# PSUM bank assignment for the expert-score, weight-transpose and output tiles, and the semaphores of the weight-folding prologue

A Trainium2 kernel in raw Bass, reviewed for correctness before it was run.

## The reference

~~~python
import numpy as np
import jax
import jax.numpy as jnp
def _softmax(x, axis=-1):
    return jax.nn.softmax(x, axis=axis)
def _gelu(x):
    return jax.nn.gelu(x, approximate=True)
def _silu(x):
    return jax.nn.silu(x)
def _sigmoid(x):
    return jax.nn.sigmoid(x)
def _layernorm(x, axis=-1, eps=1e-05):
    m = jnp.mean(x, axis=axis, keepdims=True)
    v = jnp.var(x, axis=axis, keepdims=True)
    return (x - m) / jnp.sqrt(v + eps)
def _scatter_add(tgt, idx, src, axis=0):
    return tgt.at[idx].add(src)
def _segment_sum(src, seg, n):
    return jax.ops.segment_sum(src, seg, n)
kernel_name = 'mk_adj_ffn_d1_adj_r2_a2baca'
def setup_inputs(seed: int=0):
    np.random.seed(seed)
    _w = jnp.asarray
    def _rec_inputs():
        import jax
        import jax.numpy as jnp
        _gk = jax.random.key(seed)
        x = -0.0002928 + 1 * jax.random.normal(jax.random.fold_in(_gk, 1), (3327, 256), jnp.float32)
        _a = jax.random.bernoulli(jax.random.fold_in(_gk, 2), 0.00240457, (3327, 3327))
        adj = _a.astype(jnp.int32)
        return (x, adj)
    x, adj = _rec_inputs()
    def _L0_gnn_setup():
        import jax, jax.numpy as jnp
        import numpy as np
        N, D_IN, D_OUT = (4096, 256, 256)
        key = jax.random.key(seed)
        ks = jax.random.split(key, 8)
        scale_in = 1.0 / np.sqrt(D_IN)
        scale_cat = 1.0 / np.sqrt(2 * D_OUT)
        return {'x': jax.random.normal(ks[0], (N, D_IN), dtype=jnp.float32), 'adj': jax.random.randint(ks[1], (N, N), 0, 2, dtype=jnp.int32), 'W_self': jax.random.uniform(ks[2], (D_IN, D_OUT), jnp.float32, -scale_in, scale_in), 'b_self': jax.random.uniform(ks[3], (D_OUT,), jnp.float32, -scale_in, scale_in), 'W_nb': jax.random.uniform(ks[4], (D_IN, D_OUT), jnp.float32, -scale_in, scale_in), 'b_nb': jax.random.uniform(ks[5], (D_OUT,), jnp.float32, -scale_in, scale_in), 'W_comb': jax.random.uniform(ks[6], (2 * D_OUT, D_OUT), jnp.float32, -scale_cat, scale_cat), 'b_comb': jax.random.uniform(ks[7], (D_OUT,), jnp.float32, -scale_cat, scale_cat)}
    _L0_gnn_all = _L0_gnn_setup()
    _L0_gnn_in = {k: v for k, v in _L0_gnn_all.items() if k in ('W_self', 'b_self', 'W_nb', 'b_nb', 'W_comb', 'b_comb')}
    del _L0_gnn_all
    def _L0_ffn_setup():
        import jax, jax.numpy as jnp
        import numpy as np
        N_DIM = 256
        HEADS = 8
        NUM_EXPERTS = 32768
        NUM_KEYS = 128
        DIM_KEY = 128
        TOPK = 16
        SCALE = 0.02
        key = jax.random.key(seed)
        k0, k1, k2, k3, k4 = jax.random.split(key, 5)
        x = jax.random.normal(k0, (1, 1024, N_DIM), dtype=jnp.float32)
        W_q = jax.random.normal(k1, (N_DIM, 2 * HEADS * DIM_KEY), dtype=jnp.float32) * SCALE
        keys = jax.random.normal(k2, (HEADS, NUM_KEYS, 2, DIM_KEY), dtype=jnp.float32) * SCALE
        down_embed = jax.random.normal(k3, (NUM_EXPERTS, N_DIM), dtype=jnp.float32) * SCALE
        up_embed = jax.random.normal(k4, (NUM_EXPERTS, N_DIM), dtype=jnp.float32) * SCALE
        return {'x': x, 'W_q': W_q, 'keys': keys, 'down_embed': down_embed, 'up_embed': up_embed}
    _L0_ffn_all = _L0_ffn_setup()
    _L0_ffn_in = {k: v for k, v in _L0_ffn_all.items() if k in ('W_q', 'keys', 'down_embed', 'up_embed')}
    del _L0_ffn_all
    return {'x': x, 'adj': adj, 'L0_gnn_W_self': _L0_gnn_in['W_self'], 'L0_gnn_b_self': _L0_gnn_in['b_self'], 'L0_gnn_W_nb': _L0_gnn_in['W_nb'], 'L0_gnn_b_nb': _L0_gnn_in['b_nb'], 'L0_gnn_W_comb': _L0_gnn_in['W_comb'], 'L0_gnn_b_comb': _L0_gnn_in['b_comb'], 'L0_ffn_W_q': _L0_ffn_in['W_q'], 'L0_ffn_keys': _L0_ffn_in['keys'], 'L0_ffn_down_embed': _L0_ffn_in['down_embed'], 'L0_ffn_up_embed': _L0_ffn_in['up_embed']}
def reference(x, adj, L0_gnn_W_self, L0_gnn_b_self, L0_gnn_W_nb, L0_gnn_b_nb, L0_gnn_W_comb, L0_gnn_b_comb, L0_ffn_W_q, L0_ffn_keys, L0_ffn_down_embed, L0_ffn_up_embed):
    import jax
    import jax.numpy as jnp
    def _L0_gnn_ref(x, adj, W_self, b_self, W_nb, b_nb, W_comb, b_comb):
        import jax, jax.numpy as jnp
        import numpy as np
        N, D_IN, D_OUT = (4096, 256, 256)
        mask = (adj > 0).astype(x.dtype)
        deg = jnp.sum(mask, axis=1, keepdims=True)
        agg = mask @ x / jnp.maximum(deg, 1.0)
        self_f = x @ W_self + b_self
        nb_f = agg @ W_nb + b_nb
        combined = jnp.concatenate([self_f, nb_f], axis=-1)
        out = combined @ W_comb + b_comb
        return jax.nn.relu(out)
    def _L0_ffn_ref(x, W_q, keys, down_embed, up_embed):
        import jax, jax.numpy as jnp
        import numpy as np
        N_DIM = 256
        HEADS = 8
        NUM_EXPERTS = 32768
        NUM_KEYS = 128
        DIM_KEY = 128
        TOPK = 16
        SCALE = 0.02
        b, n, d = x.shape
        q = (x @ W_q).reshape(b, n, 2, HEADS, DIM_KEY).transpose(2, 0, 1, 3, 4)
        sim = jnp.einsum('pbnhd,hkpd->pbnhk', q, keys)
        sx, ix = jax.lax.top_k(sim[0], TOPK)
        sy, iy = jax.lax.top_k(sim[1], TOPK)
        all_scores = (sx[..., :, None] + sy[..., None, :]).reshape(b, n, HEADS, TOPK * TOPK)
        scores, pk_idx = jax.lax.top_k(all_scores, TOPK)
        w_down = down_embed[pk_idx]
        w_up = up_embed[pk_idx]
        h = jnp.einsum('bnd,bnhkd->bnhk', x, w_down)
        h = jax.nn.gelu(h, approximate=False)
        h = jax.nn.softmax(scores, axis=-1) * h
        return jnp.einsum('bnhk,bnhkd->bnd', h, w_up)
    x = x + _L0_gnn_ref(_layernorm(x, axis=-1), adj, L0_gnn_W_self, L0_gnn_b_self, L0_gnn_W_nb, L0_gnn_b_nb, L0_gnn_W_comb, L0_gnn_b_comb)
    x = x + _L0_ffn_ref(_layernorm(x, axis=-1)[None], L0_ffn_W_q, L0_ffn_keys, L0_ffn_down_embed, L0_ffn_up_embed)[0]
    return x
_drawn_inputs = setup_inputs
def setup_inputs(seed=0):
    import zlib
    import numpy as np
    out = dict(_drawn_inputs(seed))
    spreads = {}
    factors = {'L0_gnn_b_self': 6.226,
     'L0_gnn_b_nb': 5.268,
     'L0_gnn_b_comb': 3.171,
     'L0_ffn_W_q': 8.0,
     'L0_ffn_keys': 8.0,
     'L0_ffn_down_embed': 8.0,
     'L0_ffn_up_embed': 8.0}
    for name, (base, spread) in spreads.items():
        noise = np.random.default_rng([zlib.crc32(name.encode()), seed]).standard_normal(out[name].shape)
        drawn = base * np.exp(spread * noise) if base else spread * noise
        out[name] = jnp.asarray(drawn.astype(out[name].dtype))
    for name, factor in factors.items():
        out[name] = (out[name] * factor).astype(out[name].dtype)
    return out
~~~

## The kernel before

This version failed with a data race:

~~~text
PsumBankConflict: PSUM bank conflict (core 0): Activation READ(sim_ps0) and the earlier PE WRITE(sim_ps0) both use PSUM bank 4, partitions 0-31, and nothing orders them: the earlier instruction is PE instruction #24 and engine Activation is only synchronized with PE instructions through #16. Two engines may not access one 2048-byte PSUM bank within the same 32-partition quadrant at the same time, reads included and whether or not their bytes overlap (here partitions 0-127 on PE and 0-127 on Activation): the bank is one single-ported RAM per partition and the hardware does not arbitrate. On trn2 the NEFF runs to completion and NRT reports TRAINIUM_NC_ERROR_TYPE_PSUM_COLLISION (NRT_EXEC_COMPLETED_WITH_ERR, code 1004), a colliding read can return corrupted data and a colliding Activation or DVE write is mostly dropped; measured for every pairing of a PE write, an Activation read or write and a DVE read or write in one block, clean across quadrants and across banks. Order the two with a semaphore wait, or put them on different banks. (neuron-cc's scheduler fences such pairs, in a pass concourse does not run; Tile serializes the accesses to each PSUM bank.)
Prior Instruction I-2864 :  PE Matmult out=[dt.float32@sim_ps0_set+384:[[512, 128], [1, 128]]] in=[dt.float32@x1_set+4992:[[6656, 128], [1, 128]], dt.float32@x1_set+1792:[[6656, 128], [1, 128]]] start_tensor_calc=True stop_tensor_calc=True tile_size=(128, 128) tile_position=(0, 0)  update:S[folded]++1
[cut]
~~~

~~~python
from contextlib import ExitStack
import numpy as np
import concourse.bass as bass
from concourse import mybir
from concourse.alu_op_type import AluOpType as ALU
ACT = mybir.ActivationFunctionType
AX = mybir.AxisListType
F32, F16, BF16, I32 = mybir.dt.float32, mybir.dt.float16, mybir.dt.bfloat16, mybir.dt.int32
P = 128
D = 256
KD = D // P
HEADS, KEYS, TOPK = 8, 128, 16
EPS = 1e-5
UP = 2048.0
TAKEN = -(2.0 ** 127)
RECTS = [(0, 1, 16), (1, 1, 8), (2, 2, 5), (4, 4, 3), (8, 8, 1)]
SLOTS = [(i0 + a) * TOPK + b for i0, ni, nj in RECTS for a in range(ni) for b in range(nj)]
S = len(SLOTS)
assert all(i * TOPK + j in SLOTS for i in range(TOPK) for j in range(TOPK) if (i + 1) * (j + 1) <= TOPK)
def graph_and_experts(nc, x, adj_t, wself_t, wnb_t, wcomb, bcols, bcomb, wq_t, keys_t, down_t, up, out):
    N = x.shape[0]
    T = (N + P - 1) // P
    LAST = N - (T - 1) * P
    CA = 20
    PH = 2 * HEADS
    assert T % 2 == 0
    with ExitStack() as ctx:
        def sb(name, shape, dt=F32):
            return ctx.enter_context(nc.sbuf_tensor(name, shape, dt))
        def psum(name, shape, dt=F32):
            return ctx.enter_context(nc.psum_tensor(name, shape, dt))
        def sem(name):
            return ctx.enter_context(nc.semaphore(name))
        xs = sb("xs", [P, T, D])
        hi = sb("hi", [P, T, D + 2], F16)
        lo = sb("lo", [P, T, D], F16)
        x1 = sb("x1", [P, T, D])
        wsim = sb("wsim", [P, KD, PH * KEYS])
        wab = sb("wab", [P, 4, D])
        cvec = sb("cvec", [1, D])
        up_row = sb("up_row", [1, P])
        down_sb = sb("down_sb", [P, KD, S])
        up_sb = sb("up_sb", [S, D])
        ident = sb("ident", [P, P])
        neg_half = sb("neg_half", [P, T])
        eps = sb("eps", [P, T])
        gelu_all = sb("gelu_all", [P, T, S])
        wn_in = sb("wn_in", [P, KD, D])
        b_in = sb("b_in", [P, 4])
        bc_in = sb("bc_in", [1, D])
        x1_flat = x1[:].rearrange("p t d -> p (t d)")
        wq_in = x1_flat[:, 0:PH * D].rearrange("p (q d) -> p q d", q=PH)
        keys_in = x1_flat[:, PH * D:PH * (D + KEYS)].rearrange("p (q k) -> p q k", q=PH)
        ws_in = x1_flat[:, PH * (D + KEYS):PH * (D + KEYS) + KD * D].rearrange("p (k d) -> p k d", k=KD)
        wc_in = gelu_all[:].rearrange("p t s -> p (t s)")[:, 0:4 * D].rearrange("p (k d) -> p k d", k=4)
        st6 = sb("st6", [P, T, 6])
        mv = sb("mv", [P, T, 2])
        rs0 = sb("rs0", [P, T])
        rs1 = sb("rs1", [P, T])
        rs2 = sb("rs2", [P, T])
        raw = sb("raw", [P, 2, T, P], I32)
        inv = sb("inv", [P, CA, P], BF16)
        mask = sb("mask", [P, 2, T, P], F16)
        deg1 = sb("deg1", [P, 2])
        rdeg = sb("rdeg", [P, 2])
        aggn = sb("aggn", [P, D])
        xs_cur = sb("xs_cur", [P, 2, D])
        x_cur = sb("x_cur", [P, 2, D])
        lhs4 = sb("lhs4", [P, 4, P])
        r1 = sb("r1", [P, D])
        st6b = sb("st6b", [P, 6])
        mvb = sb("mvb", [P, 2])
        veps = sb("veps", [P, 1])
        rstd = sb("rstd", [P, 1])
        x2 = sb("x2", [P, D])
        x2t = sb("x2t", [P, KD, P])
        sim_sb = sb("sim_sb", [P, 2, PH, KEYS])
        hpair = sb("hpair", [P, 2, S])
        rest = sb("rest", [P, 4, KEYS])
        s16 = sb("s16", [P, 2, 2, HEADS, TOPK])
        cand = sb("cand", [P, 2, HEADS, S])
        m8 = sb("m8", [P, HEADS, 8])
        m8b = sb("m8b", [P, HEADS, 8])
        rem1 = sb("rem1", [P, HEADS, S])
        rem2 = sb("rem2", [P, HEADS, S])
        below = sb("below", [P, HEADS, S])
        e1 = sb("e1", [P, HEADS, S])
        sel = sb("sel", [P, HEADS, S])
        zsum = sb("zsum", [P, HEADS])
        zrec = sb("zrec", [P, HEADS])
        prob = sb("prob", [P, HEADS, S])
        half4 = sb("half4", [P, 4, S])
        half2 = sb("half2", [P, 2, S])
        coef = sb("coef", [P, S])
        w = sb("w", [P, S])
        wt = sb("wt", [S, P])
        out_sb = sb("out_sb", [P, 2, D])
        agg_ps = [psum(f"agg_ps{b}", [P, 512]) for b in range(2)]
        tp_ps = psum("tp_ps", [P, 4, P])
        mix_ps = psum("mix_ps", [P, 512])
        ob_ps, h_ps, wt_ps = mix_ps[:, 0:D], mix_ps[:, D:D + S], mix_ps[0:S, 320:320 + P]
        sim_ps = [psum(f"sim_ps{b}", [P, 4, KEYS]) for b in range(2)]
        tp2_ps = psum("tp2_ps", [P, 512])
        up_ps = psum("up_ps", [P, 512])
        x_in = [sem(f"x_in{q}") for q in range(2)]
        fold_in, small_in, expert_in = sem("fold_in"), sem("small_in"), sem("expert_in")
        filled, ident_ready, zeroed = sem("filled"), sem("ident_ready"), sem("zeroed")
        stat_steps, stats_x, rstd_x = sem("stat_steps"), sem("stats_x"), sem("rstd_x")
        scale_x, xs_ready, hi_ready, lo_ready = sem("scale_x"), sem("xs_ready"), sem("hi_ready"), sem("lo_ready")
        folded, fold_kept = sem("folded"), sem("fold_kept")
        raw_loaded, xs_loaded, x_loaded, stored = sem("raw_loaded"), sem("xs_loaded"), sem("x_loaded"), sem("stored")
        inv_ready, mask_act, mask_pool = sem("inv_ready"), sem("mask_act"), sem("mask_pool")
        agg_done, deg_step, rdeg_ready, aggn_ready = sem("agg_done"), sem("deg_step"), sem("rdeg_ready"), sem("aggn_ready")
        tp_done, lhs_ready, ob_done, r1_ready, x1_ready = (
            sem("tp_done"), sem("lhs_ready"), sem("ob_done"), sem("r1_ready"), sem("x1_ready"))
        st_step, mv_ready, veps_step, rstd_ready, x2_ready = (
            sem("st_step"), sem("mv_ready"), sem("veps_step"), sem("rstd_ready"), sem("x2_ready"))
        tp2_done, x2t_ready, sim_done, sim_ready, h_done, h_ready, gelu_ready = (
            sem("tp2_done"), sem("x2t_ready"), sem("sim_done"), sem("sim_ready"), sem("h_done"), sem("h_ready"),
            sem("gelu_ready"))
        ranked, cand_ready, below_ready, e1_ready, sel_ready, z_step, zrec_ready = (
            sem("ranked"), sem("cand_ready"), sem("below_ready"), sem("e1_ready"), sem("sel_ready"), sem("z_step"),
            sem("zrec_ready"))
        steps = [sem("steps_even"), sem("steps_odd")]
        pool_step, w_ready, wt_done, wt_ready, up_done, out_ready = (
            sem("pool_step"), sem("w_ready"), sem("wt_done"), sem("wt_ready"), sem("up_done"), sem("out_ready"))
        apart_dve, apart_act, apart_pool, apart_pe = sem("apart_dve"), sem("apart_act"), sem("apart_pool"), sem("apart_pe")
        def wait_apart(eng, s, value, own):
            eng.wait_ge(s, value)
            eng.sem_inc(own, 1)
        def tiles_loop(eng, first, last, offsets, step):
            lo_i = 2 - min(offsets) + (-min(offsets)) % 2
            n2 = (T - 1 - max(offsets) - lo_i + 1) // 2
            for i in range(first, lo_i):
                step(i, i % 2, lambda off, i=i: 0 <= i + off < T)
            with eng.Fori(lo_i // 2, lo_i // 2 + n2) as pair:
                step(pair * 2, 0, lambda off: True)
                step(pair * 2 + 1, 1, lambda off: True)
            for i in range(lo_i + 2 * n2, last + 1):
                step(i, i % 2, lambda off, i=i: 0 <= i + off < T)
        def at_least(eng, s, value):
            if type(value) is not int or value > 0:
                eng.wait_ge(s, value)
        block = ctx.enter_context(nc.Block())
        @block.sync
        def _(sp):
            half = T // 2
            sp.dma_start(xs[:, 0:half, :], x[0:half * P, :].rearrange("(t p) d -> p t d", p=P)).then_inc(x_in[0], 16)
            sp.dma_start(xs[:, half:T - 1, :],
                         x[half * P:(T - 1) * P, :].rearrange("(t p) d -> p t d", p=P)).then_inc(x_in[1], 16)
            sp.wait_ge(zeroed, 1)
            sp.dma_start(xs[0:LAST, T - 1, :], x[(T - 1) * P:N, :]).then_inc(x_in[1], 16)
            def load_raw(t, b):
                at_least(sp, inv_ready, t - 1)
                at_least(sp, mask_pool, t - 1)
                sp.dma_start(raw[:, b], adj_t[bass.ds(t, 1)].rearrange("o p c i -> (o p) c i")).then_inc(raw_loaded, 16)
            def load_cur(t, b):
                if type(t) is int and t == 0:
                    sp.wait_ge(lo_ready, 2)
                at_least(sp, tp_done, t - 1)
                at_least(sp, x1_ready, t - 1)
                sp.dma_start(xs_cur[:, b], xs[:, bass.ds(t, 1), :].rearrange("p o d -> p (o d)")).then_inc(xs_loaded, 16)
                rows = LAST if type(t) is int and t == T - 1 else P
                sp.dma_start(x_cur[0:rows, b], x[bass.ds(t * P, rows), :]).then_inc(x_loaded, 16)
            def store(t, b):
                sp.wait_ge(out_ready, t + 1)
                rows = LAST if type(t) is int and t == T - 1 else P
                sp.dma_start(out[bass.ds(t * P, rows), :], out_sb[0:rows, b]).then_inc(stored, 16)
            def step(i, b, live):
                if live(4):
                    load_raw(i + 4, b)
                if live(2):
                    load_cur(i + 2, b)
                if live(-3):
                    store(i - 3, 1 - b)
            tiles_loop(sp, -4, T + 2, (-3, 4), step)
            sp.wait_ge(stored, 16 * T)
        @block.gpsimd
        def _(pool):
            pool.memset(ident[:], 0.0).then_inc(filled, 1)
            pool.memset(neg_half[:], -0.5).then_inc(filled, 1)
            pool.memset(eps[:], EPS).then_inc(filled, 1)
            pool.memset(up_row[:], UP).then_inc(filled, 1)
            pool.memset(hi[:, :, D:D + 2], 1.0).then_inc(filled, 1)
            pool.memset(x_cur[:], 0.0).then_inc(filled, 1)
            pool.wait_ge(filled, 6)
            pool.affine_select(out=ident[:], in_=ident[:], compare_op=ALU.not_equal, fill=1.0, base=0,
                               pattern=[[-1, P]], channel_multiplier=1).then_inc(ident_ready, 1)
            half = T // 2
            for q in range(2):
                r = slice(q * half, (q + 1) * half)
                pool.wait_ge(stats_x, (q + 1) * half)
                pool.tensor_tensor(rs0[:, r], mv[:, r, 1], eps[:, r], ALU.add).then_inc(rstd_x, 1)
                pool.wait_ge(rstd_x, 2 * q + 1)
                pool.tensor_tensor(rs1[:, r], rs0[:, r], neg_half[:, r], ALU.pow).then_inc(rstd_x, 1)
            pool.wait_ge(hi_ready, 2)
            pool.tensor_tensor(lo[:, half:T], xs[:, half:T], hi[:, half:T, 0:D], ALU.subtract).then_inc(lo_ready, 1)
            def pairs(t, b):
                wait_apart(pool, ranked, 4 * t + 4, apart_pool)
                slot = 0
                for i0, ni, nj in RECTS:
                    o = cand[:, b, :, slot:slot + ni * nj].rearrange("p h (i j) -> p h i j", j=nj)
                    sx = s16[:, b, 0, :, i0:i0 + ni].rearrange("p h (i o) -> p h i o", o=1)
                    sy = s16[:, b, 1, :, 0:nj].rearrange("p h (o j) -> p h o j", o=1)
                    last = pool.tensor_tensor(o, sx.to_broadcast([P, HEADS, ni, nj]),
                                              sy.to_broadcast([P, HEADS, ni, nj]), ALU.add)
                    slot += ni * nj
                last.then_inc(cand_ready, 1)
                wait_apart(pool, cand_ready, t + 1, apart_pool)
                at_least(pool, e1_ready, t)
                pool.tensor_tensor(below[:], cand[:, b], cand[:, b, :, 0:1].to_broadcast([P, HEADS, S]),
                                   ALU.subtract).then_inc(below_ready, 1)
            def weigh(t, b):
                wait_apart(pool, zrec_ready, t + 1, apart_pool)
                pool.tensor_tensor(prob[:], sel[:],
                                   zrec[:].rearrange("p (h o) -> p h o", o=1).to_broadcast([P, HEADS, S]),
                                   ALU.mult).then_inc(pool_step, 1)
                wait_apart(pool, pool_step, 4 * t + 1, apart_pool)
                pool.tensor_tensor(half4[:], prob[:, 0:4], prob[:, 4:8], ALU.add).then_inc(pool_step, 1)
                wait_apart(pool, pool_step, 4 * t + 2, apart_pool)
                pool.tensor_tensor(half2[:], half4[:, 0:2], half4[:, 2:4], ALU.add).then_inc(pool_step, 1)
                wait_apart(pool, pool_step, 4 * t + 3, apart_pool)
                pool.tensor_tensor(coef[:], half2[:, 0], half2[:, 1], ALU.add).then_inc(pool_step, 1)
                wait_apart(pool, pool_step, 4 * t + 4, apart_pool)
                if type(t) is not int or t > 0:
                    wait_apart(pool, wt_done, t, apart_pool)
                wait_apart(pool, gelu_ready, t + 2 - b, apart_pool)
                pool.tensor_tensor(w[:], coef[:], gelu_all[:, bass.ds(t, 1), :].rearrange("p o s -> p (o s)"),
                                   ALU.mult).then_inc(w_ready, 1)
            def residual(t, b):
                wait_apart(pool, r1_ready, t + 1, apart_pool)
                wait_apart(pool, x_loaded, 16 * t + 16, apart_pool)
                pool.tensor_tensor(x1[:, bass.ds(t, 1), :].rearrange("p o d -> p (o d)"), r1[:], x_cur[:, b],
                                   ALU.add).then_inc(x1_ready, 1)
            def rstd_of(t):
                wait_apart(pool, mv_ready, t + 1, apart_pool)
                pool.tensor_tensor(veps[:], mvb[:, 1:2], eps[:, 0:1], ALU.add).then_inc(veps_step, 1)
                wait_apart(pool, veps_step, t + 1, apart_pool)
                pool.tensor_tensor(rstd[:], veps[:], neg_half[:, 0:1], ALU.pow).then_inc(rstd_ready, 1)
            def mask_part(t, b):
                wait_apart(pool, raw_loaded, 16 * t + 16, apart_pool)
                if type(t) is not int or t > 1:
                    wait_apart(pool, agg_done, t - 1, apart_pool)
                pool.tensor_scalar(mask[:, b, CA:T], raw[:, b, CA:T], 1.0, 0.0, ALU.min,
                                   ALU.max).then_inc(mask_pool, 1)
            def step(i, b, live):
                if live(-1):
                    pairs(i - 1, 1 - b)
                if live(-2):
                    weigh(i - 2, b)
                if live(1):
                    residual(i + 1, 1 - b)
                    rstd_of(i + 1)
                if live(3):
                    mask_part(i + 3, 1 - b)
            tiles_loop(pool, -3, T + 1, (-2, 3), step)
        @block.scalar
        def _(act):
            act.dma_start(wc_in, wcomb.rearrange("(c p) d -> p c d", p=P)).then_inc(small_in, 16)
            act.dma_start(wn_in[:], wnb_t.rearrange("(c p) d -> p c d", p=P)).then_inc(small_in, 16)
            act.dma_start(ws_in, wself_t.rearrange("(c p) d -> p c d", p=P)).then_inc(small_in, 16)
            act.dma_start(b_in[:], bcols).then_inc(small_in, 16)
            act.dma_start(bc_in[:], bcomb).then_inc(small_in, 16)
            act.dma_start(wq_in, wq_t).then_inc(fold_in, 16)
            act.dma_start(keys_in, keys_t).then_inc(fold_in, 16)
            act.dma_start(down_sb[:], down_t.rearrange("(c p) s -> p c s", p=P)).then_inc(expert_in, 16)
            act.dma_start(up_sb[:], up).then_inc(expert_in, 16)
            act.wait_ge(folded, 1)
            act.copy(wab[:, 0:2], tp_ps[:].rearrange("p (a b) k -> p a (b k)", a=2)).then_inc(fold_kept, 1)
            act.wait_ge(folded, 2)
            act.copy(wab[:, 2:4], tp2_ps[:].rearrange("p (a d) -> p a d", a=2)).then_inc(fold_kept, 1)
            for n in range(8):
                act.wait_ge(folded, 4 + n)
                act.copy(wsim[:, n % 2, (n // 2) * 512:(n // 2 + 1) * 512],
                         sim_ps[n % 2][:].rearrange("p a k -> p (a k)")).then_inc(fold_kept, 1)
            half = T // 2
            for q in range(2):
                act.wait_ge(xs_ready, (q + 1) * half)
                act.copy(hi[:, q * half:(q + 1) * half, 0:D], xs[:, q * half:(q + 1) * half]).then_inc(hi_ready, 1)
            def mask_inv(t, b, r):
                if r == 0:
                    act.wait_ge(raw_loaded, 16 * t + 16)
                    at_least(act, mask_act, t)
                act.activation(inv[:], raw[:, b, 0:CA], ACT.Relu, bias=1.0, scale=-1.0).then_inc(inv_ready, 1)
            def mask_of(t, b):
                act.wait_ge(inv_ready, t + 1)
                at_least(act, agg_done, t - 1)
                act.activation(mask[:, b, 0:CA], inv[:], ACT.Relu, bias=1.0, scale=-1.0).then_inc(mask_act, 1)
            def mean(t, b):
                act.wait_ge(rdeg_ready, t + 1)
                act.activation(aggn[:], agg_ps[b][:, 0:D], ACT.Copy, scale=rdeg[:, b:b + 1]).then_inc(aggn_ready, 1)
            def keep_lhs(t):
                act.wait_ge(tp_done, t + 1)
                act.copy(lhs4[:], tp_ps[:]).then_inc(lhs_ready, 1)
            def relu(t):
                act.wait_ge(ob_done, t + 1)
                at_least(act, x1_ready, t)
                act.activation(r1[:], ob_ps, ACT.Relu, scale=1.0 / UP).then_inc(r1_ready, 1)
            def keep_x2t(t):
                act.wait_ge(tp2_done, t + 1)
                act.copy(x2t[:].rearrange("p k n -> p (k n)"), tp2_ps[:, 0:D]).then_inc(x2t_ready, 1)
            def keep_sim(t, b, g):
                act.wait_ge(sim_done, 4 * t + g + 1)
                at_least(act, ranked, 4 * t - 4)
                act.copy(sim_sb[:, b, 4 * g:4 * g + 4], sim_ps[g % 2][:]).then_inc(sim_ready, 1)
            def keep_h(t, b):
                act.wait_ge(h_done, t + 1)
                act.copy(hpair[:, b], h_ps).then_inc(h_ready, 1)
            def gelu_two(t):
                wait_apart(act, h_ready, t + 2, apart_act)
                act.activation(gelu_all[:, bass.ds(t, 2), :], hpair[:], ACT.Gelu).then_inc(gelu_ready, 2)
            def exp(t):
                act.wait_ge(below_ready, t + 1)
                at_least(act, sel_ready, t)
                act.activation(e1[:], below[:], ACT.Exp).then_inc(e1_ready, 1)
            def keep_wt(t):
                act.wait_ge(wt_done, t + 1)
                act.copy(wt[:], wt_ps).then_inc(wt_ready, 1)
            def step(i, b, live):
                if live(1):
                    mean(i + 1, 1 - b)
                if b and live(0):
                    gelu_two(i - 1)
                if live(1):
                    keep_lhs(i + 1)
                if live(-1):
                    exp(i - 1)
                if live(3):
                    mask_inv(i + 3, 1 - b, 0)
                if live(1):
                    relu(i + 1)
                if live(3):
                    mask_of(i + 3, 1 - b)
                if live(-2):
                    keep_wt(i - 2)
                if live(1):
                    keep_x2t(i + 1)
                    for g in range(4):
                        keep_sim(i + 1, 1 - b, g)
                    keep_h(i + 1, 1 - b)
            tiles_loop(act, -3, T + 1, (-2, 3), step)
        @block.vector
        def _(dve):
            half = T // 2
            dve.memset(xs[:, T - 1, :], 0.0).then_inc(zeroed, 1)
            for q in range(2):
                dve.wait_ge(x_in[q], 16 * (q + 1))
                for t in range(q * half, (q + 1) * half):
                    dve.bn_stats(st6[:, t], xs[:, t]).then_inc(stat_steps, 1)
                for t in range(q * half, (q + 1) * half):
                    dve.wait_ge(stat_steps, t + 1)
                    dve.bn_aggr(mv[:, t], st6[:, t]).then_inc(stats_x, 1)
                r = slice(q * half, (q + 1) * half)
                dve.wait_ge(rstd_x, 2 * q + 2)
                dve.tensor_scalar(rs2[:, r], rs1[:, r], UP, None, ALU.mult).then_inc(scale_x, 1)
                dve.wait_ge(scale_x, q + 1)
                for t in range(q * half, (q + 1) * half):
                    dve.tensor_scalar(xs[:, t], xs[:, t], mv[:, t, 0:1], rs2[:, t:t + 1], ALU.subtract,
                                      ALU.mult).then_inc(xs_ready, 1)
            dve.wait_ge(folded, 3)
            dve.wait_ge(small_in, 80)
            dve.tensor_tensor(cvec[:], up_ps[0:1, 0:D], bc_in[:], ALU.add).then_inc(fold_kept, 1)
            dve.wait_ge(hi_ready, 1)
            dve.tensor_tensor(lo[:, 0:half], xs[:, 0:half], hi[:, 0:half, 0:D], ALU.subtract).then_inc(lo_ready, 1)
            def degree(t, b):
                dve.wait_ge(agg_done, t + 1)
                dve.tensor_scalar(deg1[:, b:b + 1], agg_ps[b][:, D:D + 1], 1.0, None, ALU.max).then_inc(deg_step, 1)
                dve.wait_ge(deg_step, t + 1)
                dve.reciprocal(rdeg[:, b:b + 1], deg1[:, b:b + 1]).then_inc(rdeg_ready, 1)
            count = [0, 0]
            def signal(ins, b):
                count[b] += 1
                ins.then_inc(steps[b], 1)
                return count[b]
            def rank(t, b, sb_, g):
                wait_apart(dve, sim_ready, 4 * t + g + 1, apart_dve)
                if type(t) is not int or t > 1:
                    wait_apart(dve, cand_ready, t - 1, apart_dve)
                rows = range(4 * g, 4 * g + 4)
                top = [s16[:, b, q // HEADS, q % HEADS] for q in rows]
                done = [signal(dve.max(top[k][:, 0:8], sim_sb[:, b, q]), sb_) for k, q in enumerate(rows)]
                for k, q in enumerate(rows):
                    dve.wait_ge(steps[sb_], done[k])
                    done[k] = signal(dve.match_replace(rest[:, k], top[k][:, 0:8], sim_sb[:, b, q], TAKEN), sb_)
                for k in range(4):
                    dve.wait_ge(steps[sb_], done[k])
                    last = dve.max(top[k][:, 8:16], rest[:, k])
                    if k < 3:
                        signal(last, sb_)
                last.then_inc(ranked, 1)
            def take(t, b, sb_):
                wait_apart(dve, cand_ready, t + 1, apart_dve)
                for h0 in (0, 4):
                    hs = range(h0, h0 + 4)
                    n = {h: signal(dve.max(m8[:, h], cand[:, b, h]), sb_) for h in hs}
                    for h in hs:
                        dve.wait_ge(steps[sb_], n[h])
                        n[h] = signal(dve.match_replace(rem1[:, h], m8[:, h], cand[:, b, h], TAKEN), sb_)
                    for h in hs:
                        dve.wait_ge(steps[sb_], n[h])
                        n[h] = signal(dve.max(m8b[:, h], rem1[:, h]), sb_)
                    for h in hs:
                        dve.wait_ge(steps[sb_], n[h])
                        n[h] = signal(dve.match_replace(rem2[:, h], m8b[:, h], rem1[:, h], TAKEN), sb_)
                dve.wait_ge(steps[sb_], n[HEADS - 1])
            def select(t):
                dve.wait_ge(e1_ready, t + 1)
                at_least(dve, w_ready, t)
                dve.scalar_tensor_tensor(out=sel[:], in0=rem2[:], scalar=TAKEN, in1=e1[:], op0=ALU.is_equal,
                                         op1=ALU.mult).then_inc(sel_ready, 1)
            def norm(t):
                dve.wait_ge(sel_ready, t + 1)
                dve.tensor_reduce(zsum[:], sel[:], AX.X, ALU.add).then_inc(z_step, 1)
                dve.wait_ge(z_step, t + 1)
                dve.reciprocal(zrec[:], zsum[:]).then_inc(zrec_ready, 1)
            def stats(t):
                wait_apart(dve, x1_ready, t + 1, apart_dve)
                dve.bn_stats(st6b[:], x1[:, bass.ds(t, 1), :].rearrange("p o d -> p (o d)")).then_inc(st_step, 1)
                wait_apart(dve, st_step, t + 1, apart_dve)
                dve.bn_aggr(mvb[:], st6b[:]).then_inc(mv_ready, 1)
            def normalise(t):
                dve.wait_ge(rstd_ready, t + 1)
                at_least(dve, tp2_done, t)
                dve.tensor_scalar(x2[:], x1[:, bass.ds(t, 1), :].rearrange("p o d -> p (o d)"), mvb[:, 0:1], rstd[:],
                                  ALU.subtract, ALU.mult).then_inc(x2_ready, 1)
            def finish(t, b):
                dve.wait_ge(up_done, t + 1)
                if type(t) is not int or t > 1:
                    dve.wait_ge(stored, 16 * t - 16)
                dve.tensor_tensor(out_sb[:, b], up_ps[:, 0:D], x1[:, bass.ds(t, 1), :].rearrange("p o d -> p (o d)"),
                                  ALU.add).then_inc(out_ready, 1)
            def step(i, b, live):
                if count[1 - b]:
                    dve.wait_ge(steps[1 - b], count[1 - b])
                    dve.sem_clear(steps[1 - b])
                count[1 - b] = 0
                count[b] = 0
                if live(1):
                    degree(i + 1, 1 - b)
                if live(0):
                    for g in range(3):
                        rank(i, b, b, g)
                if live(1):
                    stats(i + 1)
                if live(0):
                    rank(i, b, b, 3)
                if live(1):
                    normalise(i + 1)
                if live(-1):
                    take(i - 1, 1 - b, b)
                    select(i - 1)
                    norm(i - 1)
                if live(-2):
                    finish(i - 2, b)
            tiles_loop(dve, -1, T + 1, (-2, 1), step)
        @block.tensor
        def _(pe):
            pe.wait_ge(small_in, 80)
            for dst, src, c0 in ((tp_ps[:].rearrange("p (a b) k -> p a (b k)", a=2), wn_in, 2),
                                 (tp2_ps[:].rearrange("p (a d) -> p a d", a=2), ws_in, 0)):
                for m in range(KD):
                    for k in range(KD):
                        mm = pe.matmul(dst[:, m], src[:, k, m * P:(m + 1) * P], wc_in[:, c0 + k], start=(k == 0),
                                       stop=(k == KD - 1))
                mm.then_inc(folded, 1)
            for c in range(4):
                mm = pe.matmul(up_ps[0:1, 0:D], b_in[:, c:c + 1], wc_in[:, c], start=(c == 0), stop=(c == 3))
            mm.then_inc(folded, 1)
            pe.wait_ge(fold_in, 32)
            for n in range(8):
                if n > 1:
                    pe.wait_ge(fold_kept, n + 1)
                for a in range(4):
                    q = 4 * (n // 2) + a
                    mm = pe.matmul(sim_ps[n % 2][:, a], wq_in[:, q, (n % 2) * P:(n % 2 + 1) * P], keys_in[:, q],
                                   start=True, stop=True)
                mm.then_inc(folded, 1)
            pe.wait_ge(fold_kept, 11)
            pe.wait_ge(ident_ready, 1)
            pe.wait_ge(expert_in, 32)
            def aggregate(t, b, c0, c1):
                if c0 == 0:
                    pe.wait_ge(mask_act, t + 1)
                    pe.wait_ge(mask_pool, t + 1)
                    at_least(pe, aggn_ready, t - 1)
                for c in range(c0, c1):
                    if c == 0 and type(t) is int and t == 0:
                        pe.wait_ge(hi_ready, 2)
                        pe.wait_ge(lo_ready, 2)
                    if c > 0:
                        pe.matmul(agg_ps[b][:, 0:D], mask[:, b, c], lo[:, c], start=False, stop=False)
                    mm = pe.matmul(agg_ps[b][:, 0:D + 1], mask[:, b, c], hi[:, c, 0:D + 1], start=(c == 0),
                                   stop=(c == T - 1))
                    if c == 0:
                        pe.matmul(agg_ps[b][:, 0:D], mask[:, b, c], lo[:, c], start=False, stop=False)
                return mm
            def turn(t, b):
                pe.wait_ge(aggn_ready, t + 1)
                pe.wait_ge(xs_loaded, 16 * t + 16)
                at_least(pe, lhs_ready, t)
                for k in range(KD):
                    pe.transpose(tp_ps[:, k], aggn[:, k * P:(k + 1) * P], ident[:])
                for k in range(KD):
                    mm = pe.transpose(tp_ps[:, KD + k], xs_cur[:, b, k * P:(k + 1) * P], ident[:])
                mm.then_inc(tp_done, 1)
            def combine(t):
                pe.wait_ge(lhs_ready, t + 1)
                at_least(pe, r1_ready, t)
                for q in range(4):
                    pe.matmul(ob_ps, lhs4[:, q], wab[:, q], start=(q == 0), stop=False)
                pe.matmul(ob_ps, up_row[:], cvec[:], start=False, stop=True).then_inc(ob_done, 1)
            def turn_x2(t):
                pe.wait_ge(x2_ready, t + 1)
                at_least(pe, x2t_ready, t)
                for k in range(KD):
                    mm = pe.transpose(tp2_ps[:, k * P:(k + 1) * P], x2[:, k * P:(k + 1) * P], ident[:])
                mm.then_inc(tp2_done, 1)
            def similar(t):
                pe.wait_ge(x2t_ready, t + 1)
                for g in range(4):
                    at_least(pe, sim_ready, 4 * t + g - 1)
                    for k in range(KD):
                        mm = pe.matmul(sim_ps[g % 2][:].rearrange("p a k -> p (a k)"), x2t[:, k],
                                       wsim[:, k, g * 512:(g + 1) * 512], start=(k == 0), stop=(k == KD - 1))
                    mm.then_inc(sim_done, 1)
                at_least(pe, h_ready, t)
                for k in range(KD):
                    mm = pe.matmul(h_ps, x2t[:, k], down_sb[:, k], start=(k == 0), stop=(k == KD - 1))
                mm.then_inc(h_done, 1)
            def turn_w(t):
                at_least(pe, wt_ready, t)
                wait_apart(pe, w_ready, t + 1, apart_pe)
                pe.transpose(wt_ps, w[:], ident[:]).then_inc(wt_done, 1)
            def ascend(t):
                pe.wait_ge(wt_ready, t + 1)
                at_least(pe, out_ready, t)
                pe.matmul(up_ps[:, 0:D], wt[:], up_sb[:], start=True, stop=True).then_inc(up_done, 1)
            def step(i, b, live):
                if live(1):
                    turn(i + 1, 1 - b)
                if live(2):
                    aggregate(i + 2, b, 0, 9)
                if live(1):
                    combine(i + 1)
                if live(2):
                    aggregate(i + 2, b, 9, 18)
                if live(-2):
                    turn_w(i - 2)
                if live(2):
                    aggregate(i + 2, b, 18, T).then_inc(agg_done, 1)
                if live(1):
                    turn_x2(i + 1)
                if live(-2):
                    ascend(i - 2)
                if live(1):
                    similar(i + 1)
            tiles_loop(pe, -2, T + 1, (-2, 2), step)
def kernel(x, adj, L0_gnn_W_self, L0_gnn_b_self, L0_gnn_W_nb, L0_gnn_b_nb, L0_gnn_W_comb, L0_gnn_b_comb,
           L0_ffn_W_q, L0_ffn_keys, L0_ffn_down_embed, L0_ffn_up_embed):
    import numpy as _np
    import concourse.bacc as _bacc
    from concourse import mybir as _mybir
    from concourse.bass_utils import run_bass_kernel_spmd as _run
    x, adj = _np.asarray(x), _np.asarray(adj)
    n = x.shape[0]
    tiles = -(-n // P)
    square = _np.zeros((tiles * P, tiles * P), adj.dtype)
    square[:n, :n] = adj
    adj_t = square.reshape(tiles, P, tiles, P).transpose(0, 3, 2, 1)
    wq_t = _np.asarray(L0_ffn_W_q).T.reshape(2 * HEADS, P, D).transpose(1, 0, 2)
    keys_t = _np.asarray(L0_ffn_keys).transpose(3, 2, 0, 1).reshape(P, 2 * HEADS, KEYS)
    b_self, b_nb = _np.asarray(L0_gnn_b_self), _np.asarray(L0_gnn_b_nb)
    bcols = _np.concatenate([b_self, b_nb]).reshape(4, P).T
    given = {
        "x": x,
        "adj_t": adj_t,
        "wself_t": _np.asarray(L0_gnn_W_self).T,
        "wnb_t": _np.asarray(L0_gnn_W_nb).T,
        "wcomb": _np.asarray(L0_gnn_W_comb),
        "bcols": bcols,
        "bcomb": _np.asarray(L0_gnn_b_comb).reshape(1, D),
        "wq_t": wq_t,
        "keys_t": keys_t,
        "down_t": _np.asarray(L0_ffn_down_embed)[SLOTS].T,
        "up": _np.asarray(L0_ffn_up_embed)[SLOTS],
    }
    nc = _bacc.Bacc("TRN2", target_bir_lowering=False, num_devices=1)
    arrays, args = {}, []
    for name, a in given.items():
        a = _np.ascontiguousarray(a)
        arrays[f"in_{name}"] = a
        args.append(nc.dram_tensor(f"in_{name}", a.shape, _mybir.dt.from_np(a.dtype), kind="ExternalInput").ap())
    out = nc.dram_tensor("out_x", (n, D), _mybir.dt.float32, kind="ExternalOutput").ap()
    graph_and_experts(nc, *args, out)
    r = _run(nc, [arrays], core_ids=[0])
    return r.results[0]["out_x"]
~~~

## The change

The change gives the GNN output its own PSUM bank. It moves the expert pre-activation `h_ps` into the bank of the `x2` transpose and the weight transpose `wt_ps` into the bank of the up-projection, so that each shared bank holds consecutive stages of one chain. The waits on `h_ready` and `out_ready` move to the first PE write of each chain and cover the whole bank. The bias fold on VectorE gets its own semaphore `cvec_ready`, so `fold_kept` counts ScalarE copies only and paces the reuse of `sim_ps` in the fold.

~~~diff
--- before.py
+++ after.py
@@ -96,19 +96,20 @@
         wt = sb("wt", [S, P])
         out_sb = sb("out_sb", [P, 2, D])
         agg_ps = [psum(f"agg_ps{b}", [P, 512]) for b in range(2)]
         tp_ps = psum("tp_ps", [P, 4, P])
-        mix_ps = psum("mix_ps", [P, 512])
-        ob_ps, h_ps, wt_ps = mix_ps[:, 0:D], mix_ps[:, D:D + S], mix_ps[0:S, 320:320 + P]
+        ob_bank = psum("ob_bank", [P, 512])
+        ob_ps = ob_bank[:, 0:D]
         sim_ps = [psum(f"sim_ps{b}", [P, 4, KEYS]) for b in range(2)]
         tp2_ps = psum("tp2_ps", [P, 512])
         up_ps = psum("up_ps", [P, 512])
+        h_ps, wt_ps = tp2_ps[:, D:D + S], up_ps[0:S, D:D + P]
         x_in = [sem(f"x_in{q}") for q in range(2)]
         fold_in, small_in, expert_in = sem("fold_in"), sem("small_in"), sem("expert_in")
         filled, ident_ready, zeroed = sem("filled"), sem("ident_ready"), sem("zeroed")
         stat_steps, stats_x, rstd_x = sem("stat_steps"), sem("stats_x"), sem("rstd_x")
         scale_x, xs_ready, hi_ready, lo_ready = sem("scale_x"), sem("xs_ready"), sem("hi_ready"), sem("lo_ready")
-        folded, fold_kept = sem("folded"), sem("fold_kept")
+        folded, fold_kept, cvec_ready = sem("folded"), sem("fold_kept"), sem("cvec_ready")
         raw_loaded, xs_loaded, x_loaded, stored = sem("raw_loaded"), sem("xs_loaded"), sem("x_loaded"), sem("stored")
         inv_ready, mask_act, mask_pool = sem("inv_ready"), sem("mask_act"), sem("mask_pool")
         agg_done, deg_step, rdeg_ready, aggn_ready = sem("agg_done"), sem("deg_step"), sem("rdeg_ready"), sem("aggn_ready")
         tp_done, lhs_ready, ob_done, r1_ready, x1_ready = (
@@ -358,9 +359,9 @@
                     dve.tensor_scalar(xs[:, t], xs[:, t], mv[:, t, 0:1], rs2[:, t:t + 1], ALU.subtract,
                                       ALU.mult).then_inc(xs_ready, 1)
             dve.wait_ge(folded, 3)
             dve.wait_ge(small_in, 80)
-            dve.tensor_tensor(cvec[:], up_ps[0:1, 0:D], bc_in[:], ALU.add).then_inc(fold_kept, 1)
+            dve.tensor_tensor(cvec[:], up_ps[0:1, 0:D], bc_in[:], ALU.add).then_inc(cvec_ready, 1)
             dve.wait_ge(hi_ready, 1)
             dve.tensor_tensor(lo[:, 0:half], xs[:, 0:half], hi[:, 0:half, 0:D], ALU.subtract).then_inc(lo_ready, 1)
             def degree(t, b):
                 dve.wait_ge(agg_done, t + 1)
@@ -474,9 +475,10 @@
                     q = 4 * (n // 2) + a
                     mm = pe.matmul(sim_ps[n % 2][:, a], wq_in[:, q, (n % 2) * P:(n % 2 + 1) * P], keys_in[:, q],
                                    start=True, stop=True)
                 mm.then_inc(folded, 1)
-            pe.wait_ge(fold_kept, 11)
+            pe.wait_ge(fold_kept, 10)
+            pe.wait_ge(cvec_ready, 1)
             pe.wait_ge(ident_ready, 1)
             pe.wait_ge(expert_in, 32)
             def aggregate(t, b, c0, c1):
                 if c0 == 0:
@@ -510,9 +512,9 @@
                     pe.matmul(ob_ps, lhs4[:, q], wab[:, q], start=(q == 0), stop=False)
                 pe.matmul(ob_ps, up_row[:], cvec[:], start=False, stop=True).then_inc(ob_done, 1)
             def turn_x2(t):
                 pe.wait_ge(x2_ready, t + 1)
-                at_least(pe, x2t_ready, t)
+                at_least(pe, h_ready, t)
                 for k in range(KD):
                     mm = pe.transpose(tp2_ps[:, k * P:(k + 1) * P], x2[:, k * P:(k + 1) * P], ident[:])
                 mm.then_inc(tp2_done, 1)
             def similar(t):
@@ -522,19 +524,17 @@
                     for k in range(KD):
                         mm = pe.matmul(sim_ps[g % 2][:].rearrange("p a k -> p (a k)"), x2t[:, k],
                                        wsim[:, k, g * 512:(g + 1) * 512], start=(k == 0), stop=(k == KD - 1))
                     mm.then_inc(sim_done, 1)
-                at_least(pe, h_ready, t)
                 for k in range(KD):
                     mm = pe.matmul(h_ps, x2t[:, k], down_sb[:, k], start=(k == 0), stop=(k == KD - 1))
                 mm.then_inc(h_done, 1)
             def turn_w(t):
-                at_least(pe, wt_ready, t)
+                at_least(pe, out_ready, t)
                 wait_apart(pe, w_ready, t + 1, apart_pe)
                 pe.transpose(wt_ps, w[:], ident[:]).then_inc(wt_done, 1)
             def ascend(t):
                 pe.wait_ge(wt_ready, t + 1)
-                at_least(pe, out_ready, t)
                 pe.matmul(up_ps[:, 0:D], wt[:], up_sb[:], start=True, stop=True).then_inc(up_done, 1)
             def step(i, b, live):
                 if live(1):
                     turn(i + 1, 1 - b)
~~~

## The check

The check is the build for the chip, then a run in the instruction-level simulator with its race detector on. The run must end, and the outputs must be finite and agree with the reference within bounds. The ways it can end:

A. it passes
B. a data race: two accesses to the same memory (SBUF, PSUM or DRAM) that nothing orders, a PSUM bank conflict among them
C. a semaphore race: a wait that different increments can meet, or an increment or clear that is not ordered with a wait and can change what the wait sees
D. deadlock or hang: instructions wait on each other for ever, whether the build finds the cycle, the simulator stops, or the run times out
E. NaN or inf turns up in an output or on the way
F. wrong values: finite, but they differ from the reference by more than the check allows
G. a read of memory that was never written or still holds another tile's data, or an access out of bounds
H. the build refuses the kernel: no space, an operand or instruction that the hardware rules do not allow, or a check of the builder such as low-precision accumulation
I. the chip stops the program with an error

## The review, before the run

**Fold prologue.** The earlier conflict has a plain cause. `fold_kept` was raised by ScalarE and also by VectorE's `cvec` add, so `pe.wait_ge(fold_kept, n + 1)` at n=2 could be met without the copy of n=0.
- Now only ScalarE raises it: 1 is the `tp_ps` copy, 2 the `tp2_ps` copy, and 3+n is copy n.
- n=2 waits for 3 (copy 0), and n=7 waits for 8 (copy 5, same bank). The final wait of 10 is 2+8.
- `cvec_ready` has one increment and one wait, before any later write to `up_ps`.

**Bank count.** Two `agg_ps`, `tp_ps`, `ob_bank`, two `sim_ps`, `tp2_ps` and `up_ps` make eight full banks. S = 16+8+10+12+8 = 54, so `h_ps` is columns 256–309 and `wt_ps` is rows 0–53, columns 256–383. Both fit.

**Bank `tp2_ps`.** The order per tile is `turn_x2`, `keep_x2t`, the h matmuls, `keep_h`.
- `similar` waits `x2t_ready >= t+1` before it writes `h_ps`, so ScalarE's read of the transpose is over.
- `turn_x2(t)` has `at_least(pe, h_ready, t)`, so `keep_h(t-1)` is over. PE order then covers the dropped wait in `similar`.
- The start flag of the h group clears only bits, and the transpose beside it has already been read.

**Bank `up_ps`.** The order is `turn_w`, `keep_wt`, `ascend`, `finish`.
- `turn_w(t)` waits `out_ready >= t`, which is the end of `finish(t-1)`.
- `ascend(t)` waits `wt_ready >= t+1`. The dropped `wt_ready` wait in `turn_w` is covered because `ascend(t-1)` already waited for that value.
- ScalarE's and VectorE's reads of this bank are ordered through PE.

**Other banks.** `ob_ps` is guarded by `r1_ready`, `tp_ps` by `lhs_ready`, and `sim_ps` by `sim_ready >= 4t+g-1`, which is group g-2. `agg_ps` is guarded by `aggn_ready >= t-1`; `mean` follows `degree` through `rdeg_ready`, so both readers are covered.

**Deadlock.** At PE step k, `turn_w(k-2)` needs `finish(k-3)`, the end of VectorE step k-1. That step needs only step k-1 or earlier of the other engines, among them `ascend(k-3)`, `exp(k-2)`, `pairs(k-2)`, `weigh(k-3)`, `residual(k)` and `rstd_of(k)`. `turn_x2(k+1)` needs `keep_h(k)`, the end of ScalarE step k-1. No cycle appears. The first trips ask for zero and are skipped by `at_least`.

**Loops.** T=26. PE and VectorE unroll to i=3, loop over 4–23 and finish with a tail. ScalarE and GpSimd loop over 4–21, SP over 6–21. `steps` reaches 44+32=76 in every full trip, and i=3 is already full, so the count traced into the loop holds. The clear follows a wait for all increments.

**SBUF reuse.** `x2t`, `wt`, `w`, `hpair`, `cand`, `s16`, `sel`, `zrec`, `e1`, `below`, `mvb`, `rstd` and `out_sb` each have a direct or transitive wait before rewriting. The fold inputs aliased in `x1` and `gelu_all` are read before `combine(0)`, hence before the first rewrite.

**Space and uninitialised reads.** SBUF comes to about 209 KB per partition, unchanged. The last tile's missing row of `xs` is zeroed, and `x_cur` is memset.

**Numerics.** The fp16 hi/lo pair scaled by 2048 peaks near 11,000 and keeps about 22 bits. The 54 slots cover every pair that can be in the top 16. Exponents are at most zero. A rare near-tie at rank 16 moves an output slightly.

**Least trust.** `raw_loaded`, `xs_loaded`, `x_loaded` and `stored` each serve two DMAs in flight on one queue, for example `load_raw(0)` and `load_raw(1)` before a wait for 16. The Trainium skill's page on DMA bandwidth and descriptors warns that a later DMA's engine completions can fill an earlier one's count. The change does not touch these waits, and the earlier run stopped before it reached them. A checker that treats each DMA's increment as whole and in queue order accepts them.

A 0.78, B 0.06, C 0.07, D 0.02, E 0.01, F 0.03, G 0.01, H 0.01, I 0.01

Forecast: A

## The result

The version failed with a semaphore race.

~~~text
SemaphoreRace: Activation (I-823) waits for semaphore $118 raw_loaded >= 16, which can be met by SP (I-56) (incremented it to 16) and also by SP (I-57) (incremented it to 32): on hardware the wait may pass after either.
~~~

## The repair

A later version passed the same check. Against the failing version:

~~~diff
--- before.py
+++ after.py
@@ -109,7 +109,8 @@
         stat_steps, stats_x, rstd_x = sem("stat_steps"), sem("stats_x"), sem("rstd_x")
         scale_x, xs_ready, hi_ready, lo_ready = sem("scale_x"), sem("xs_ready"), sem("hi_ready"), sem("lo_ready")
         folded, fold_kept, cvec_ready = sem("folded"), sem("fold_kept"), sem("cvec_ready")
-        raw_loaded, xs_loaded, x_loaded, stored = sem("raw_loaded"), sem("xs_loaded"), sem("x_loaded"), sem("stored")
+        raw_loaded, xs_loaded, x_loaded, stored = (
+            [sem(f"{n}_{e}") for e in ("even", "odd")] for n in ("raw_loaded", "xs_loaded", "x_loaded", "stored"))
         inv_ready, mask_act, mask_pool = sem("inv_ready"), sem("mask_act"), sem("mask_pool")
         agg_done, deg_step, rdeg_ready, aggn_ready = sem("agg_done"), sem("deg_step"), sem("rdeg_ready"), sem("aggn_ready")
         tp_done, lhs_ready, ob_done, r1_ready, x1_ready = (
@@ -139,6 +140,8 @@
                 step(pair * 2 + 1, 1, lambda off: True)
             for i in range(lo_i + 2 * n2, last + 1):
                 step(i, i % 2, lambda off, i=i: 0 <= i + off < T)
+        def loads(t, b):
+            return 8 * (t - b) + 16
         def at_least(eng, s, value):
             if type(value) is not int or value > 0:
                 eng.wait_ge(s, value)
@@ -154,19 +157,19 @@
             def load_raw(t, b):
                 at_least(sp, inv_ready, t - 1)
                 at_least(sp, mask_pool, t - 1)
-                sp.dma_start(raw[:, b], adj_t[bass.ds(t, 1)].rearrange("o p c i -> (o p) c i")).then_inc(raw_loaded, 16)
+                sp.dma_start(raw[:, b], adj_t[bass.ds(t, 1)].rearrange("o p c i -> (o p) c i")).then_inc(raw_loaded[b], 16)
             def load_cur(t, b):
                 if type(t) is int and t == 0:
                     sp.wait_ge(lo_ready, 2)
                 at_least(sp, tp_done, t - 1)
                 at_least(sp, x1_ready, t - 1)
-                sp.dma_start(xs_cur[:, b], xs[:, bass.ds(t, 1), :].rearrange("p o d -> p (o d)")).then_inc(xs_loaded, 16)
+                sp.dma_start(xs_cur[:, b], xs[:, bass.ds(t, 1), :].rearrange("p o d -> p (o d)")).then_inc(xs_loaded[b], 16)
                 rows = LAST if type(t) is int and t == T - 1 else P
-                sp.dma_start(x_cur[0:rows, b], x[bass.ds(t * P, rows), :]).then_inc(x_loaded, 16)
+                sp.dma_start(x_cur[0:rows, b], x[bass.ds(t * P, rows), :]).then_inc(x_loaded[b], 16)
             def store(t, b):
                 sp.wait_ge(out_ready, t + 1)
                 rows = LAST if type(t) is int and t == T - 1 else P
-                sp.dma_start(out[bass.ds(t * P, rows), :], out_sb[0:rows, b]).then_inc(stored, 16)
+                sp.dma_start(out[bass.ds(t * P, rows), :], out_sb[0:rows, b]).then_inc(stored[b], 16)
             def step(i, b, live):
                 if live(4):
                     load_raw(i + 4, b)
@@ -175,7 +178,8 @@
                 if live(-3):
                     store(i - 3, 1 - b)
             tiles_loop(sp, -4, T + 2, (-3, 4), step)
-            sp.wait_ge(stored, 16 * T)
+            for b in range(2):
+                sp.wait_ge(stored[b], 8 * T)
         @block.gpsimd
         def _(pool):
             pool.memset(ident[:], 0.0).then_inc(filled, 1)
@@ -230,7 +234,7 @@
                                    ALU.mult).then_inc(w_ready, 1)
             def residual(t, b):
                 wait_apart(pool, r1_ready, t + 1, apart_pool)
-                wait_apart(pool, x_loaded, 16 * t + 16, apart_pool)
+                wait_apart(pool, x_loaded[b], loads(t, b), apart_pool)
                 pool.tensor_tensor(x1[:, bass.ds(t, 1), :].rearrange("p o d -> p (o d)"), r1[:], x_cur[:, b],
                                    ALU.add).then_inc(x1_ready, 1)
             def rstd_of(t):
@@ -239,7 +243,7 @@
                 wait_apart(pool, veps_step, t + 1, apart_pool)
                 pool.tensor_tensor(rstd[:], veps[:], neg_half[:, 0:1], ALU.pow).then_inc(rstd_ready, 1)
             def mask_part(t, b):
-                wait_apart(pool, raw_loaded, 16 * t + 16, apart_pool)
+                wait_apart(pool, raw_loaded[b], loads(t, b), apart_pool)
                 if type(t) is not int or t > 1:
                     wait_apart(pool, agg_done, t - 1, apart_pool)
                 pool.tensor_scalar(mask[:, b, CA:T], raw[:, b, CA:T], 1.0, 0.0, ALU.min,
@@ -280,7 +284,7 @@
                 act.copy(hi[:, q * half:(q + 1) * half, 0:D], xs[:, q * half:(q + 1) * half]).then_inc(hi_ready, 1)
             def mask_inv(t, b, r):
                 if r == 0:
-                    act.wait_ge(raw_loaded, 16 * t + 16)
+                    act.wait_ge(raw_loaded[b], loads(t, b))
                     at_least(act, mask_act, t)
                 act.activation(inv[:], raw[:, b, 0:CA], ACT.Relu, bias=1.0, scale=-1.0).then_inc(inv_ready, 1)
             def mask_of(t, b):
@@ -427,7 +431,7 @@
             def finish(t, b):
                 dve.wait_ge(up_done, t + 1)
                 if type(t) is not int or t > 1:
-                    dve.wait_ge(stored, 16 * t - 16)
+                    dve.wait_ge(stored[b], loads(t, b) - 16)
                 dve.tensor_tensor(out_sb[:, b], up_ps[:, 0:D], x1[:, bass.ds(t, 1), :].rearrange("p o d -> p (o d)"),
                                   ALU.add).then_inc(out_ready, 1)
             def step(i, b, live):
@@ -498,7 +502,7 @@
                 return mm
             def turn(t, b):
                 pe.wait_ge(aggn_ready, t + 1)
-                pe.wait_ge(xs_loaded, 16 * t + 16)
+                pe.wait_ge(xs_loaded[b], loads(t, b))
                 at_least(pe, lhs_ready, t)
                 for k in range(KD):
                     pe.transpose(tp_ps[:, k], aggn[:, k * P:(k + 1) * P], ident[:])
~~~

## Why

**The fault.** All adjacency loads raise one semaphore: `sp.dma_start(raw[:, b], ...).then_inc(raw_loaded, 16)`. Two of them may be in flight together. The guards before the load are `at_least(sp, inv_ready, t - 1)` and `at_least(sp, mask_pool, t - 1)`. They hold load t back only until tile t-2 has left its slot, so load t-1 may still be moving.

**Order of events.**
- SP's step -4 issues load 0 into slot 0. Its guards ask for -1, so `at_least` emits no wait.
- Step -3 issues load 1 into slot 1. Its guards ask for 0, so again there is no wait.
- Step -2 would issue load 2, but that needs `inv_ready` and `mask_pool` at 1, so it comes after tile 0 has been consumed.

Only `load_raw` raises `raw_loaded`. The increments to 16 and to 32 in the message are therefore loads 0 and 1. ScalarE's only waits on it are `act.wait_ge(raw_loaded, 16 * t + 16)`, so a wait for 16 is tile 0.

Each load is split over engines that finish independently, each adding 1. A total of 16 can be made of part of load 0 and part of load 1. The message says that "on hardware the wait may pass after either". The pattern holds at every later tile but the last too, with loads t and t+1.

The reviewed change did not write these lines. The earlier run ended in ScalarE's fold copies, which come before `mask_inv` in its stream. Clearing that conflict let the run reach this wait.

**The repair.** `raw_loaded` becomes a pair indexed by slot. Loads t and t+1 now raise different semaphores. Load t+2, the next on the same semaphore, is issued only after `inv_ready` and `mask_pool` show that both readers of tile t have passed their waits. So each wait has one set of increments that can meet it. This cures the fault rather than hiding it.

The new target is `8 * (t - b) + 16`: 16 for tiles 0 and 1, 32 for tiles 2 and 3. The waits in `mask_inv` and `mask_part` use it.

The hunks for `xs_loaded`, `x_loaded` and `stored` do not bear on the printed message, but they remove the same pattern:
- `load_cur(1)` has no positive guard on consumption of tile 0, so loads 0 and 1 share a count.
- `finish(t)` asks of `stored` the total through store t-2, so stores t-2 and t-1 can overlap while it waits.

With T = 26, each parity has 13 stores, or 208 = `8 * T`, which matches the new final wait. No hunk is unrelated to this pattern.

Semaphores such as `small_in` (five DMAs, wait for 80) also collect several loads. They are sound, because their waits ask for the full total.

**Not settled.** No run shows whether splitting `raw_loaded` alone would pass, or whether the checker would have named the other three. No run shows a wrong value from the early wait either. The PSUM and `cvec_ready` lines stay unchanged in the passing version.

## On a chip

Yes, it could do harm: the Trainium skill's page "DMA: Bandwidth & Descriptors" reports stale partitions on trn2 when two DMAs in flight share a semaphore, because the later one's engine completions fill the count. Here ScalarE or GpSimd could build a mask from bytes of `raw` that are unwritten or still belong to tile t-2, and nothing in the code would flag it. By that page's rule the last `x_cur` load, with 127 rows, uses one engine and posts 15 increments at once, so tile 24's wait for 400 could pass with a single one of its own engines done (384 + 15 + 1; derived, not run).

## The review in hindsight

The review named the cause and the very pair: "`load_raw(0)` and `load_raw(1)` before a wait for 16". It then chose A, with C at 0.07.

The step that went wrong is "A checker that treats each DMA's increment as whole and in queue order accepts them." That model of the checker was assumed; no code and no tool output supported it. It also contradicts the page cited two sentences earlier, by which completion is not in order even on one queue.

The remark that the change "does not touch these waits, and the earlier run stopped before it reached them" is true, but it means the waits were untested. It was a reason for more doubt.

The code was enough to decide. The guard `t - 1` in `load_raw` permits two loads on one semaphore, and `16 * t + 16` asks for only part of what both can deliver. `x_loaded`, `xs_loaded` and `stored` repeat the shape.

The review's account of the `tp2_ps` and `up_ps` banks and of the `fold_kept` counts held up: the later version keeps those lines and passes.

## What to carry to other kernels

For every semaphore raised by DMAs, count how many of those DMAs can be in flight while a wait is pending. If more than one can, a wait for less than the sum of them all can be met by the wrong one, even when one queue issues both. Give each buffer slot its own semaphore, and check that the next DMA on it is issued only after the previous one's waiters have passed. When a change clears an early failure, review the waits that the earlier run never reached as if they were new.
